# A change to a kernel

A Trainium2 kernel in raw Bass. Each change is traced through the code before it is run; then its result is given, and at the end why.

## The inputs

From the reference program:

~~~python
kernel_name = 'mk_vit_tower_d1_tok_img256_r4_1b7fe9'
~~~

The reference program's inputs, by name, type and shape:

~~~text
x: float32 [16, 64, 128, 64]
L0_tok_W: float32 [64, 1152]
L0_attn_Wk: float32 [64, 64]
L0_attn_Wq: float32 [64, 64]
L0_attn_Wv: float32 [64, 64]
L0_attn_Wlr: float32 [64, 1]
L0_attn_blr: float32 [1]
L0_attn_Ws: float32 [2, 64, 64]
L0_attn_bs: float32 [2, 64]
L0_ffn_route_id: int32 [64]
L0_ffn_Wi: float32 [128, 64]
L0_ffn_bi: float32 [128]
L0_ffn_Wr: float32 [2, 16, 128, 128]
L0_ffn_br: float32 [2, 16, 128]
L0_ffn_Ws: float32 [2, 1, 128, 128]
L0_ffn_bs: float32 [2, 1, 128]
L0_ffn_Wo: float32 [64, 128]
L0_ffn_bo: float32 [64]
~~~

## The kernel

This version passes the check below. Parts that the changes do not touch are left out, as marked.

~~~python
from contextlib import ExitStack
import numpy as np
import concourse.bass as bass
from concourse import mybir
F32 = mybir.dt.float32
I32 = mybir.dt.int32
ALU = mybir.AluOpType
ACT = mybir.ActivationFunctionType
AX = mybir.AxisListType
B, C, T, V = 16, 64, 128, 64
D = 64
PATCH, STRIDE = 16, 8
NP = T // STRIDE
NJ = NP // 2
COLS = NJ * V
TILES = COLS // 128
HALF = STRIDE // 2
HID, EXPERTS, LAYERS = 128, 16, 2
GROUPS = 4
GV = V // GROUPS
GC = NP * GV
XW = 2 * D + 1
WE = HID + 1
LR, WD, MAX_ALR, ADAM_EPS, LN_EPS = 1e-3, 0.01, 0.1, 1e-8, 1e-5
PACK = [
# ... lines 26 to 32 left out
AT = {}
# ... lines 34 to 37 left out
PACKED = _at
EVEN = [(0, f) for f in range(0, 9, 2)] + [(1, f) for f in range(2, 8, 2)]
ODD = [(0, f) for f in range(1, 9, 2)] + [(1, f) for f in range(1, 9, 2)]
ROUNDS = len(EVEN)
SUMS = 1 + ROUNDS.bit_length() - 1
TAIL_SUMS = SUMS + 1
def dft(part, f, k):
    a = 2 * np.pi * f * k / PATCH
    return (np.cos(a) if part == 0 else -np.sin(a)) / np.sqrt(PATCH)
# ... lines 47 to 49 left out
        for parity, (part, f) in enumerate((EVEN[n], ODD[n])):
# ... lines 51 to 56 left out
FRONT = 4
def steps(eng, lag, unroll, step, front=FRONT, done=0, end=B):
    for i in range(done, front):
        step(i, i % unroll)
    with eng.Fori(0, (end - front) // unroll) as n:
        for k in range(unroll):
            step(n * unroll + front + k, (front + k) % unroll)
    for i in range(end, B + lag):
        step(i, i % unroll)
def real(c, n=B):
    return not isinstance(c, int) or 0 <= c < n
def since(c, first):
    return not isinstance(c, int) or c >= first
def tower(nc, x, tokw, pack, experts, route, out):
    ctx = ExitStack()
    with ctx:
        def sb(name, shape, dt=F32):
            return ctx.enter_context(nc.sbuf_tensor(name, shape, dt))
        def sem(name):
            return ctx.enter_context(nc.semaphore(name))
        hT = sb("hT", [128, B * COLS])
        xT = sb("xT", [128, B * COLS])
        rows = sb("rows", [128, B * TILES * 2 * XW])
        W = sb("W", [128, PACKED])
        w = {n: W[:, a:b] for n, (a, b) in AT.items()}
        tokw_sb = xT[:, 0:2 * ROUNDS * (D + HALF + 1)]
        freq_w = tokw_sb[:, 0:2 * ROUNDS * D].rearrange("p (f a o) -> p f a o", a=1, o=D)
        coef = tokw_sb[:, 2 * ROUNDS * D:].rearrange("p (f k a) -> p f k a", k=HALF + 1, a=1)
        p_at = tokw_sb.shape[1]
        terms = xT[:, p_at:p_at + 2 * ROUNDS * HALF * D].rearrange("p (n s k o) -> p n s k o", n=ROUNDS, s=2, o=D)
        t_at = p_at + 2 * ROUNDS * HALF * D
        tails = xT[:, t_at:t_at + 2 * ROUNDS * D].rearrange("p (f o) -> p f o", o=D)
        patch_w = sb("patch_w", [128, HALF, 3, D])
        patch_end = sb("patch_end", [128, 2 * D])
        z_w = sb("z_w", [128, 2, 128])
        d_w = sb("d_w", [128, 128])
        r_w = sb("r_w", [128, 128])
        n1_bd = sb("n1_bd", [128, 128])
        logit = sb("logit", [128, B * TILES * 2])
        alr = sb("alr", [128, B * TILES * 2, 1])
# ... lines 97 to 103 left out
        route_sb = sb("route_sb", [1, B * GROUPS], I32)
        route_f = sb("route_f", [1, 4, B * GROUPS])
        route_ix = sb("route_ix", [1, B * GROUPS], I32)
        arena = sb("arena", [128, 14 * 1024])
        at = [0]
        def scratch(*shape):
            n = int(np.prod(shape))
            a = arena[:, at[0]:at[0] + n]
            at[0] += n
            if len(shape) == 2:
                return a.rearrange("p (a b) -> p a b", b=shape[1])
            if len(shape) == 3:
                return a.rearrange("p (a b c) -> p a b c", b=shape[1], c=shape[2])
            return a
        xb = scratch(2, 2 * NJ, HALF * V)
        odd_s = scratch(2, COLS)
        h_new, cen, sq, xh, xlr = (scratch(2, COLS) for _ in range(5))
        at[0] = 0
        s0, c0, s1, c1, dd, dz0 = (scratch(2, COLS) for _ in range(6))
        dzt = scratch(2, 2 * TILES, 2 * D)
        at[0] = 0
        p0, p1, hs, y1 = (scratch(2, COLS) for _ in range(4))
        h2 = scratch(2, NJ, 2 * V)
        at[0] = 0
        x2 = scratch(2, NJ, 2 * V)
        outs = scratch(2, NP * D)
        hid0, hid1 = (scratch(NP * V) for _ in range(2))
        cen2, sq2, xh2 = (scratch(NP, D) for _ in range(3))
        hidF = scratch(2, NP, 2 * V)
        resid = rows[:, 0:B // 2 * NP * D]
        e0 = B // 2 * NP * D
        e1 = e0 + LAYERS * (EXPERTS + 1) * WE
        wr = rows[:, e0:e1].rearrange("p (l e n) -> p l e n", l=LAYERS, n=WE)
        e2 = e1 + LAYERS * 2 * GROUPS * WE
        assert e2 <= B * TILES * 2 * XW
        wuse = rows[:, e1:e2].rearrange("p (l s n) -> p l s n", l=LAYERS, n=WE)
        rows3 = rows[:, :].rearrange("p (t n) -> p t n", n=XW)
        bank = [ctx.enter_context(nc.psum_tensor(f"bank{n}", [128, COLS], F32)) for n in range(8)]
        def by(ap, n):
            return ap.rearrange("p (a n) -> p a n", n=n)
        x_in = [sem("x_in0"), sem("x_in1")]
        w_in, tokw_in, wr_in, route_in = sem("w_in"), sem("tokw_in"), sem("wr_in"), sem("route_in")
        zeroed, folded, setup_pe, setup_act, setup_pool = (
            sem(n) for n in ("zeroed", "folded", "setup_pe", "setup_act", "setup_pool"))
        odd_done, even_done, odd_out, added, turned, summed, centred, squared = (
            sem(n) for n in ("odd_done", "even_done", "odd_out", "added", "turned", "summed",
                             "centred", "squared"))
        sq_summed, rooted, rate_done, normed, in_rows, xlr_done, logit_done, back_turned, stored = (
            sem(n) for n in ("sq_summed", "rooted", "rate_done", "normed", "in_rows", "xlr_done",
                             "logit_done", "back_turned", "stored"))
        kept = sem("kept")
        alr_t, alr_done, tail_done = sem("alr_t"), sem("alr_done"), sem("tail_done")
        z0_done, d_done, z1_done, s0_done, t0_done, s1_done, t1_done = (
            sem(n) for n in ("z0_done", "d_done", "z1_done", "s0_done", "t0_done", "s1_done", "t1_done"))
        m0_done, c0_done, m1_done, c1_done, ss_done, dd_done, dz1_done = (
            sem(n) for n in ("m0_done", "c0_done", "m1_done", "c1_done", "ss_done", "dd_done", "dz1_done"))
        back_done, dy_done, dz0_done, s0t_done, s0t_out, dz1t_done, dz1t_out, dz0t_done, dz0t_out = (
            sem(n) for n in ("back_done", "dy_done", "dz0_done", "s0t_done", "s0t_out", "dz1t_done",
                             "dz1t_out", "dz0t_done", "dz0t_out"))
        gw_done, learn_pe, learn_dve = sem("gw_done"), sem("learn_pe"), sem("learn_dve")
        rz0_done, rq_done, rz1_done, p0_done, p1_done, hs_done, y1_done, h2_done = (
            sem(n) for n in ("rz0_done", "rq_done", "rz1_done", "p0_done", "p1_done", "hs_done",
                             "y1_done", "h2_done"))
# ... lines 167 to 176 left out
        P_ODD, P_EVEN, P_H, P_X, P_W = bank[0:2], bank[2], bank[3], bank[5], bank[7]
        A_Z0, A_Z1, A_D, A_BACK, A_S0T, A_DZ1T, A_DZ0T, A_G = bank
        R_Z0, R_Q, R_Z1, R_T = bank[0:2], bank[2:4], bank[4], bank[5:7]
        E_O, E_X, E_H = bank[0:2], bank[2:4], bank[4:8]
        xs = x.rearrange("b c (m h t) v -> b h c m (t v)", h=2, t=HALF)
        out_rows = out.rearrange("b (v n) d -> (b v) (n d)", n=NP)
        def cols(tensor, c, n=COLS):
            return tensor[:, bass.ds(c * n, n)]
        def h2_of(k):
            return h2[:, k // 2].rearrange("p j (b v) -> p b j v", b=2)[:, k % 2]
        block = ctx.enter_context(nc.Block())
        @block.sync
        def _(sp):
            def load_x(i, k):
                if since(i, 2):
                    sp.wait_ge(even_done, i - 1)
                for h in range(2):
                    sp.dma_start(xb[64 * h:64 * h + 64, k], xs[bass.ds(i, 1), h].rearrange("o c m n -> c (o m) n")
                                 ).then_inc(x_in[k], 16)
            sp.dma_start(tokw_sb, tokw).then_inc(tokw_in, 16)
            load_x(0, 0)
            sp.dma_start(W[:, :], pack).then_inc(w_in, 16)
            load_x(1, 1)
            sp.dma_start(route_sb[:], route).then_inc(route_in, 16)
            with sp.Fori(1, B // 2) as n:
                for k in range(2):
                    load_x(2 * n + k, k)
            sp.wait_ge(gw_done, B)
            sp.dma_start(rows[:, e0:e1], experts).then_inc(wr_in, 16)
            def store(p, s, row):
                sp.wait_ge(out_added, 2 * p + 2)
                sp.dma_start(out_rows[bass.ds(row, 128), :], outs[:, s]).then_inc(out_dma[s], 16)
            with sp.Fori(0, B // 4) as n:
                for s in range(2):
                    store(2 * n + s, s, n * 256 + s * 128)
            for s in range(2):
                sp.wait_ge(out_dma[s], 16 * (B // 4))
        @block.tensor
        def _(pe):
            mm, tr = nc.tensor.matmul, nc.tensor.transpose
            pe.wait_ge(w_in, 16)
            mm(P_W[:, 0:64], w["wkt_dd"][0:64], w["w0_dd"][0:64], start=True, stop=True)
            mm(P_W[:, 64:128], w["wkt_dd"][0:64], w["w1_dd"][0:64], start=True, stop=True).then_inc(setup_pe, 1)
            pe.wait_ge(folded, SUMS + 2)
            def tokenize(i, k):
                k = k % 2
                if real(i):
                    pe.wait_ge(x_in[k], 16 * (i - k) + 32)
                    if since(i, 2):
                        pe.wait_ge(added, i - 1)
                    xm = xb[:, k].rearrange("p (j o) (t v) -> p j o t v", o=2, t=HALF)
                    for t in (0, HALF - 1, *range(1, HALF - 1)):
                        lhs = patch_w[:, t, 0:2].rearrange("p a b -> p (a b)")
                        if t < HALF - 1:
                            last = mm(P_ODD[k][:, :], lhs, xm[:, :, 1, t], start=(t == 0), stop=(t == HALF - 2))
                        else:
                            mm(P_ODD[k][:, 0:COLS - V], lhs, xm[:, 0:NJ - 1, 1, t], start=False, stop=False,
                               skip_group_check=True)
                            mm(P_ODD[k][:, COLS - V:], patch_end[:, :], xm[:, NJ - 1, 1, t], start=False,
                               stop=False, skip_group_check=True)
                    last.then_inc(odd_done, 1)
                if real(i - 1):
                    pe.wait_ge(added, i)
                    if since(i, 2):
                        pe.wait_ge(centred, i - 1)
                    for t in range(TILES):
                        last = tr(P_H[:, 128 * t:128 * t + 128], h_new[:, 1 - k, 128 * t:128 * t + 128], w["ident"])
                    last.then_inc(turned, 1)
                if real(i - 2):
                    pe.wait_ge(normed, i - 1)
                    if since(i, 3):
                        pe.wait_ge(stored, i - 2)
                    for t in range(TILES):
                        last = tr(P_X[:, 128 * t:128 * t + 128], xh[:, k, 128 * t:128 * t + 128], w["ident"])
                    last.then_inc(back_turned, 1)
                if real(i):
                    if since(i, 1):
                        pe.wait_ge(odd_out, i)
                    for t in range(HALF):
                        last = mm(P_EVEN[:, :], patch_w[:, t, 1:3].rearrange("p a b -> p (a b)"),
                                  xm[:, :, 0, t], start=(t == 0), stop=(t == HALF - 1))
                    last.then_inc(even_done, 1)
            steps(pe, 1, 2, tokenize)
            pe.wait_ge(added, B)
            pe.wait_ge(setup_pool, 1)
            def learn(i, k):
                other = 1 - k
                if real(i):
                    pe.wait_ge(stored, i + 1)
                    if since(i, 1):
                        pe.wait_ge(t0_done, i)
                    mm(A_Z0[:, :], z_w[:, 0], cols(xT, i), start=True, stop=True).then_inc(z0_done, 1)
                if real(i - 1):
                    if since(i, 2):
                        pe.wait_ge(s0t_out, i - 1)
                    for t in range(TILES):
                        tile = slice(128 * t, 128 * t + 128)
                        last = tr(A_S0T[:, tile], s0[:, other, tile], w["ident"])
                    last.then_inc(s0t_done, 1)
                if real(i):
                    if since(i, 1):
                        pe.wait_ge(dd_done, i)
                    mm(A_D[:, :], d_w[:, :], cols(xT, i), start=True, stop=True).then_inc(d_done, 1)
                if real(i - 2):
                    pe.wait_ge(dz0_done, i - 1)
                    if since(i, 3):
                        pe.wait_ge(dz0t_out, i - 2)
                    for t in range(TILES):
                        tile = slice(128 * t, 128 * t + 128)
                        last = tr(A_DZ0T[:, tile], dz0[:, k, tile], w["ident"])
                    last.then_inc(dz0t_done, 1)
                if real(i):
                    if since(i, 1):
                        pe.wait_ge(t1_done, i)
                    mm(A_Z1[:, :], z_w[:, 1], cols(xT, i), start=True, stop=False)
                    pe.wait_ge(s0_done, i + 1)
                    mm(A_Z1[:, :], w["w1_bd"], s0[:, k], start=False, stop=True).then_inc(z1_done, 1)
                if real(i - 2):
                    pe.wait_ge(s0t_out, i - 1)
                    pe.wait_ge(dz0t_out, i - 1)
                    pe.wait_ge(dz1t_out, i - 1)
                    for t in range(2 * TILES):
                        first = isinstance(i, int) and i == 2 and t == 0
                        final = isinstance(i, int) and i == B + 1 and t == 2 * TILES - 1
                        last = mm(A_G[:, 0:XW], dzt[:, k, t], cols(rows, (i - 2) * 2 * TILES + t, XW),
                                  start=first, stop=final, skip_group_check=True)
                    last.then_inc(gw_done, 1)
                if real(i - 1):
                    pe.wait_ge(dz1_done, i)
                    if since(i, 2):
                        pe.wait_ge(dy_done, i - 1)
                    mm(A_BACK[:, :], w["w1t_bd"], c1[:, other], start=True, stop=True).then_inc(back_done, 1)
                    if since(i, 2):
                        pe.wait_ge(dz1t_out, i - 1)
                    for t in range(TILES):
                        tile = slice(128 * t, 128 * t + 128)
                        last = tr(A_DZ1T[:, tile], c1[:, other, tile], w["ident"])
                    last.then_inc(dz1t_done, 1)
# ... lines 315 to 324 left out
            mm(A_Z1[:, 129:130], w["spread1"], grad_s[:, 128:129], start=True, stop=True)
            pe.wait_ge(learn_dve, 2)
            mm(A_Z1[:, 0:64], w["grad0"], gradt_s[:, 0:64], start=True, stop=True)
            mm(A_Z1[:, 64:128], w["grad1"], gradt_s[:, 64:128], start=True, stop=True).then_inc(learn_pe, 1)
            pe.wait_ge(learn_dve, 8)
            mm(A_D[:, 0:D], w["wqt_dd"][0:64], params[0:64, 0:D], start=True, stop=True).then_inc(learn_pe, 1)
            pe.wait_ge(learn_dve, 12)
            def retrieve(i, k):
                other = 1 - k % 2
                if real(i):
                    if since(i, 2):
                        pe.wait_ge(p0_done, i - 1)
                    mm(R_Z0[k % 2][:, :], r_w[:, :], cols(xT, i), start=True, stop=True).then_inc(rz0_done, 1)
                    if since(i, 2):
                        pe.wait_ge(y1_done, i - 1)
                    mm(R_Q[k % 2][:, :], w["wq_bd"], cols(xT, i), start=True, stop=True).then_inc(rq_done, 1)
                if real(i - 1):
                    pe.wait_ge(y1_done, i)
                    if since(i, 2):
                        pe.wait_ge(p1_done, i - 1)
                    mm(R_Z1[:, :], n1_bd[:, :], y1[:, other], start=True, stop=True).then_inc(rz1_done, 1)
                if k % 2 == 1 and since(i, 3):
                    pe.wait_ge(h2_done, i - 1)
                    if since(i, 5):
                        pe.wait_ge(h2t_out, i - 3)
                    pair = ((k - 3) % 4) // 2
                    for q in range(2):
                        for j in range(NJ // 2):
                            last = tr(R_T[q][:, 128 * j:128 * j + 128], h2[:, pair, q * NJ // 2 + j], w["ident"])
                        last.then_inc(h2t_done, 1)
# ... lines 355 to 413 left out
        def _(act):
            f = nc.scalar.activation
            act.wait_ge(setup_pe, 1)
            act.wait_ge(zeroed, 1)
            for h in range(2):
                part = slice(64 * h, 64 * h + 64)
                last = f(z_w[part, :, 64 * h:64 * h + 64], by(P_W[part, 0:128], 64), ACT.Copy)
            last.then_inc(setup_act, 1)
            def tokenize(i, k):
                other = 1 - k
                if real(i - 1):
                    act.wait_ge(centred, i)
                    if since(i, 3):
                        act.wait_ge(sq_summed, i - 2)
                    f(sq[:, other], cen[:, other], ACT.Square).then_inc(squared, 1)
                if real(i - 2):
                    act.wait_ge(back_turned, i - 1)
                    f(cols(xT, i - 2), P_X[:, :], ACT.Copy).then_inc(stored, 1)
                if real(i - 1):
                    act.wait_ge(sq_summed, i)
                    f(stats[:, 2, other, 0:NJ], stats[:, 1, other, 0:NJ], ACT.Sqrt, bias=eps[:, 0:1], scale=1 / D
                      ).then_inc(rooted, 1)
                if real(i - 2):
                    act.wait_ge(normed, i - 1)
                    f(rows3[:, bass.ds((i - 2) * 2 * TILES, 2 * TILES), 0:D], by(xh[:, k], D), ACT.Copy
                      ).then_inc(in_rows, 1)
                if real(i):
                    act.wait_ge(even_done, i + 1)
                    if since(i, 2):
                        act.wait_ge(added, i - 1)
                    f(odd_s[0:64, k], P_EVEN[0:64, :], ACT.Copy)
                    f(odd_s[64:128, k, 0:COLS - V], P_EVEN[64:128, V:], ACT.Copy).then_inc(odd_out, 1)
            act.wait_ge(setup_pool, 1)
            steps(act, 1, 2, tokenize)
            def learn(i, k):
                other = 1 - k
                if real(i):
                    act.wait_ge(z0_done, i + 1)
                    if since(i, 2):
                        act.wait_ge(s0t_done, i - 1)
                        act.wait_ge(z1_done, i - 1)
                        act.wait_ge(c0_done, i - 1)
                        act.wait_ge(dz0_done, i - 1)
                        act.wait_ge(ss_done, i - 1)
                    f(s0[:, k], A_Z0[:, :], ACT.Silu, bias=w["b0_dd"]).then_inc(s0_done, 1)
                    f(c0[:, k], A_Z0[:, :], ACT.Tanh, bias=half_b[:, 0:1], scale=0.5).then_inc(t0_done, 1)
                if real(i - 1):
                    act.wait_ge(s0t_done, i)
                    f(rows3[:, bass.ds((i - 1) * 2 * TILES, 2 * TILES), D:2 * D], by(A_S0T[:, :], D), ACT.Copy
                      ).then_inc(s0t_out, 1)
                if real(i):
                    act.wait_ge(z1_done, i + 1)
                    if since(i, 2):
                        act.wait_ge(c1_done, i - 1)
                        act.wait_ge(dz1t_done, i - 1)
                    f(s1[:, k], A_Z1[:, :], ACT.Silu, bias=w["b1_dd"]).then_inc(s1_done, 1)
                    f(c1[:, k], A_Z1[:, :], ACT.Tanh, bias=half_b[:, 1:2], scale=0.5).then_inc(t1_done, 1)
            learn(0, 0)
            tokenize(B + 1, 1)
            act.wait_ge(logit_done, B)
            f(alr[:, :, 0], logit[:, :], ACT.Tanh, bias=half_b[:, 2:3], scale=0.5).then_inc(alr_t, 1)
            steps(act, 1, 2, learn, done=1)
            def retrieve(i, k):
                other = 1 - k
                if real(i):
                    act.wait_ge(rz0_done, i + 1)
                    if since(i, 2):
                        act.wait_ge(y1_done, i - 1)
                    f(p0[:, k], R_Z0[k][:, :], ACT.Silu, bias=params[:, 128:129]).then_inc(p0_done, 1)
                if real(i - 1):
                    act.wait_ge(rz1_done, i)
                    if since(i, 3):
                        act.wait_ge(hs_done, i - 2)
                    f(p1[:, other], R_Z1[:, :], ACT.Silu, bias=params[:, 129:130]).then_inc(p1_done, 1)
# ... lines 488 to 540 left out
        def _(dve):
            tt, stt, ts = nc.vector.tensor_tensor, nc.vector.scalar_tensor_tensor, nc.vector.tensor_scalar
            reduce = nc.vector.tensor_reduce
            def each(a):
                return a.rearrange("p (n o) -> p n o", o=1).to_broadcast([128, a.shape[1], D])
# ... lines 546 to 569 left out
            dve.wait_ge(route_step, 3)
            stt(route_f[:, 3], route_f[:, 0], float(EXPERTS), route_f[:, 1], ALU.is_lt, ALU.mult).then_inc(route_step, 1)
            dve.wait_ge(route_step, 4)
            tt(route_f[:, 1], route_f[:, 2], route_f[:, 3], ALU.mult).then_inc(route_step, 1)
            dve.wait_ge(route_step, 5)
            ts(route_ix[:], route_f[:, 1], -1.0, float(EXPERTS), ALU.mult, ALU.add).then_inc(route_step, 1)
            dve.wait_ge(setup_pool, 1)
            def tokenize(i, k):
                other = 1 - k
                if real(i - 1):
                    total, sq_total, root, rate = (stats[:, n, other, 0:NJ] for n in range(4))
                    tokens = by(P_H[:, :], D)
                    dve.wait_ge(turned, i)
                    if since(i, 3):
                        dve.wait_ge(centred, i - 2)
                    reduce(total, tokens, AX.X, ALU.add).then_inc(summed, 1)
                    dve.wait_ge(summed, i)
                    if since(i, 3):
                        dve.wait_ge(squared, i - 2)
                        dve.wait_ge(normed, i - 2)
                    stt(by(cen[:, other], D), each(total), -1 / D, tokens, ALU.mult, ALU.add).then_inc(centred, 1)
                if real(i - 2):
                    dve.wait_ge(xlr_done, i - 1)
                    reduce(cols(logit, i - 2, 2 * TILES), by(xlr[:, k], D), AX.X, ALU.add).then_inc(logit_done, 1)
                if real(i - 1):
                    dve.wait_ge(squared, i)
                    if since(i, 3):
                        dve.wait_ge(rooted, i - 2)
                    reduce(sq_total, by(sq[:, other], D), AX.X, ALU.add).then_inc(sq_summed, 1)
                    dve.wait_ge(rooted, i)
                    if since(i, 3):
                        dve.wait_ge(normed, i - 2)
                    nc.vector.reciprocal(rate, root).then_inc(rate_done, 1)
                    dve.wait_ge(rate_done, i)
                    dve.wait_ge(centred, i)
                    if since(i, 3):
                        dve.wait_ge(back_turned, i - 2)
                        dve.wait_ge(in_rows, i - 2)
                        dve.wait_ge(xlr_done, i - 2)
                    tt(by(xh[:, other], D), by(cen[:, other], D), each(rate), ALU.mult).then_inc(normed, 1)
                if real(i):
                    dve.wait_ge(odd_done, i + 1)
                    dve.wait_ge(odd_out, i + 1)
                    if since(i, 2):
                        dve.wait_ge(turned, i - 1)
                        dve.wait_ge(kept, i - 1)
                    tt(h_new[:, k], P_ODD[k][:, :], odd_s[:, k], ALU.add).then_inc(added, 1)
            steps(dve, 2, 2, tokenize)
            def learn(i, k):
                other = 1 - k
                def turned_out_of(src, c, half):
                    return tt(dzt[:, half[0], :, half[1] * D:(half[1] + 1) * D], by(src[:, :], D),
                              alr[:, bass.ds(c * 2 * TILES, 2 * TILES), :].to_broadcast([128, 2 * TILES, D]), ALU.mult)
                def twice_derivative(s, c, made, done):
                    stt(c[:, k], s[:, k], 1.0, c[:, k], ALU.subtract, ALU.mult).then_inc(made, 1)
                    dve.wait_ge(made, i + 1)
                    return stt(c[:, k], s[:, k], 1.0, c[:, k], ALU.add, ALU.subtract).then_inc(done, 1)
                if real(i - 2):
                    dve.wait_ge(dz0t_done, i - 1)
                    if since(i, 4):
                        dve.wait_ge(gw_done, i - 3)
                    turned_out_of(A_DZ0T, i - 2, (k, 0)).then_inc(dz0t_out, 1)
                if real(i):
                    dve.wait_ge(t0_done, i + 1)
                    twice_derivative(s0, c0, m0_done, c0_done)
                    dve.wait_ge(t1_done, i + 1)
                    twice_derivative(s1, c1, m1_done, c1_done)
                if real(i - 1):
                    dve.wait_ge(back_done, i)
                    dve.wait_ge(dz1_done, i)
                    stt(dd[:, other], A_BACK[:, :], 0.5, dd[:, other], ALU.mult, ALU.add).then_inc(dy_done, 1)
                if real(i):
                    dve.wait_ge(d_done, i + 1)
                    dve.wait_ge(ss_done, i + 1)
                    tt(dd[:, k], A_D[:, :], dd[:, k], ALU.add).then_inc(dd_done, 1)
                    dve.wait_ge(dd_done, i + 1)
                    dve.wait_ge(c1_done, i + 1)
                    tt(c1[:, k], dd[:, k], c1[:, k], ALU.mult).then_inc(dz1_done, 1)
                if real(i - 1):
                    dve.wait_ge(dz1t_done, i)
                    if since(i, 3):
                        dve.wait_ge(gw_done, i - 2)
                    turned_out_of(A_DZ1T, i - 1, (other, 1)).then_inc(dz1t_out, 1)
# ... lines 653 to 676 left out
            for h in range(2):
                part, at_h = slice(64 * h, 64 * h + 64), slice(64 * h, 64 * h + 64)
                nc.vector.tensor_copy(n1_bd[part, at_h], params[part, 64:128]).then_inc(learn_dve, 1)
            dve.wait_ge(learn_pe, 3)
            for h in range(2):
                part, at_h = slice(64 * h, 64 * h + 64), slice(64 * h, 64 * h + 64)
                nc.vector.tensor_copy(r_w[part, at_h], A_D[part, 0:D]).then_inc(learn_dve, 1)
            def retrieve(i, k):
                par = k % 2
                if real(i):
                    dve.wait_ge(rq_done, i + 1)
                    dve.wait_ge(p0_done, i + 1)
                    if since(i, 2):
                        dve.wait_ge(rz1_done, i - 1)
                        dve.wait_ge(h2_done, i - 1)
                    tt(y1[:, par], R_Q[par][:, :], p0[:, par], ALU.add).then_inc(y1_done, 1)
                if real(i - 1):
                    dve.wait_ge(hs_done, i)
                    dve.wait_ge(y1_done, i)
                    if since(i, 5):
                        dve.wait_ge(h2t_done, i - 4 + par)
                    tt(h2_of((k - 1) % 4), by(hs[:, 1 - par], V), by(y1[:, 1 - par], V), ALU.add).then_inc(h2_done, 1)
                if par == 1 and since(i, 3):
                    for q in range(2):
                        dve.wait_ge(h2t_done, i - 2 + q)
                        nc.vector.tensor_copy(cols(resid, i - 3 + q), R_T[q][:, :]).then_inc(h2t_out, 1)
            def tokens_of(i):
                return cols(resid, i // 2, NP * D).rearrange("p (n d) -> p n d", d=D)
            def sum_pair(i):
                if since(i, 2):
                    dve.wait_ge(centred2, i // 2)
                reduce(stats[:, 0, 0], tokens_of(i), AX.X, ALU.add).then_inc(summed2, 1)
# ... lines 709 to 713 left out
            def sum_squares(i):
                dve.wait_ge(squared2, i // 2 + 1)
                reduce(stats[:, 1, 0], sq2, AX.X, ALU.add).then_inc(sq_summed2, 1)
# ... lines 717 to 736 left out
            def route_experts(i, k):
                par = k % 2
                if par == 0 and real(i) and since(i, 2):
                    sum_pair(i)
                    centre_pair(i)
                if since(i, 4):
                    s = (k - par) // 2
                    if par == 0 and since(i, 8):
                        dve.wait_ge(out_dma[s], 4 * i - 16 - 8 * s)
                    dve.wait_ge(wo_done, i - 3)
                    if par == 0:
                        dve.wait_ge(biased, (i - 2) // 2)
                    tt(outs[:, s, par * COLS:(par + 1) * COLS], E_O[par][:, :], cols(resid, i - 4), ALU.add
                       ).then_inc(out_added, 1)
                if par == 0 and real(i) and since(i, 2):
                    sum_squares(i)
                    scale_pair(i)
            steps(dve, 4, 4, route_experts, 2 * FRONT)
        @block.gpsimd
        def _(pool):
            tt, ts = nc.gpsimd.tensor_tensor, nc.gpsimd.tensor_scalar
            def across(row, n):
                return row.rearrange("p (a d) -> p a d", a=1).to_broadcast([128, n, D])
            pool.wait_ge(tokw_in, 16)
            tt(tails, freq_w[:, :, 0], coef[:, :, HALF].to_broadcast([128, 2 * ROUNDS, D]), ALU.mult).then_inc(tail_done, 1)
            n = ROUNDS
            while n:
                pool.wait_ge(tail_done, 1 + (ROUNDS // n).bit_length() - 1)
                tt(tails[:, 0:n], tails[:, 0:n], tails[:, n:2 * n], ALU.add).then_inc(tail_done, 1)
                n //= 2
            for buffer in (z_w, r_w, n1_bd):
                last = nc.gpsimd.memset(buffer[:], 0.0)
            last.then_inc(zeroed, 1)
            nc.gpsimd.memset(eps[:], LN_EPS)
            nc.gpsimd.memset(odd_s[:, :, COLS - V:], 0.0)
            pool.wait_ge(w_in, 16)
            ts(half_b[:, 0:2], W[:, AT["b0_dd"][0]:AT["b1_dd"][1]], 0.5, 0.0, ALU.mult, ALU.add)
            ts(half_b[:, 2:3], w["blr"], 0.5, 0.0, ALU.mult, ALU.add)
            tt(d_w[:, :], w["wk_bd"], w["wv_bd"], ALU.subtract)
            for name in ("ws0", "ws1"):
                last = tt(w[name][:, 0:HID], w[name][:, 0:HID], w["ident"], ALU.add)
            last.then_inc(setup_pool, 1)
            nc.gpsimd.memset(rows3[:, :, 2 * D:], 1.0).then_inc(setup_pool, 1)
            def tokenize(i, k):
                other = 1 - k
                if real(i):
                    pool.wait_ge(added, i + 1)
                    nc.gpsimd.tensor_copy(cols(hT, i), h_new[:, k]).then_inc(kept, 1)
                if real(i - 1):
                    pool.wait_ge(normed, i)
                    if since(i, 3):
                        pool.wait_ge(logit_done, i - 2)
                    tt(by(xlr[:, other], D), by(xh[:, other], D), across(w["wlr_row"], NJ), ALU.mult).then_inc(xlr_done, 1)
            steps(pool, 1, 2, tokenize)
            def learn(i, k):
                other = 1 - k
                if real(i):
                    pool.wait_ge(s1_done, i + 1)
                    if since(i, 2):
                        pool.wait_ge(dz0_done, i - 1)
                    tt(dd[:, k], s0[:, k], s1[:, k], ALU.add).then_inc(ss_done, 1)
                if real(i - 1):
                    pool.wait_ge(dy_done, i)
                    pool.wait_ge(c0_done, i)
                    if since(i, 3):
                        pool.wait_ge(dz0t_done, i - 2)
                    tt(dz0[:, other], dd[:, other], c0[:, other], ALU.mult).then_inc(dz0_done, 1)
            steps(pool, 1, 2, learn)
            def retrieve(i, k):
                par = k % 2
                if real(i - 1):
                    pool.wait_ge(p1_done, i)
                    if since(i, 3):
                        pool.wait_ge(h2_done, i - 2)
                    tt(hs[:, 1 - par], cols(hT, i - 1), p1[:, 1 - par], ALU.add).then_inc(hs_done, 1)
            steps(pool, 1, 2, retrieve)
            pool.wait_ge(wr_in, 16)
            pool.wait_ge(route_step, 6)
            def route_experts(i, k):
                if real(i):
                    if since(i, 2):
                        pool.wait_ge(l2_done, 2 * i - 2)
                        pool.wait_ge(hF_ready, 2 * i - 2)
                    for g in range(GROUPS):
                        e = pool.value_load(route_ix[0:1, bass.ds(i * GROUPS + g, 1)], min_val=0, max_val=EXPERTS)
                        for l, name in enumerate(("ws0", "ws1")):
                            last = tt(wuse[:, l, k * GROUPS + g], wr[:, l, bass.ds(e, 1)].rearrange("p o n -> p (o n)"),
                                      w[name], ALU.add)
                    last.then_inc(wuse_ready, 1)
                if k % 2 == 1:
                    pool.wait_ge(centred2, (i + 1) // 2)
                    pair = cols(resid, (i - 1) // 2, NP * D).rearrange("p (n d) -> p n d", d=D)
                    tt(pair, pair, across(w["bo"], NP), ALU.add).then_inc(biased, 1)
            steps(pool, 0, 2, route_experts)
def packed(inputs):
    def f(name):
        return np.asarray(inputs[name])
    eye, zero = np.eye(64, dtype=np.float32), np.zeros((64, 64), np.float32)
    def bd(a):
        return np.block([[a, zero], [zero, a]])
    def down(a):
        return np.concatenate([a, a], 0)
# ... lines 839 to 842 left out
    parts = {
# ... lines 844 to 848 left out
        "wlr_row": np.tile(wlr.T, (128, 1)),
        "blr": np.tile(f("L0_attn_blr")[None, :], (128, 1)),
# ... lines 851 to 854 left out
        "wot": f("L0_ffn_Wo").T, "bo": np.tile(f("L0_ffn_bo")[None, :], (128, 1)),
# ... lines 856 to 859 left out
def kernel(**inputs):
# ... lines 861 to 865 left out
    wr, br = np.asarray(inputs["L0_ffn_Wr"]), np.asarray(inputs["L0_ffn_br"])
    experts = np.zeros((HID, LAYERS, EXPERTS + 1, WE), wr.dtype)
# ... lines 868 to 877 left out
    args = [nc.dram_tensor(n, a.shape, mybir.dt.from_np(a.dtype), kind="ExternalInput").ap()
            for n, a in arrays.items()]
    out = nc.dram_tensor("out", (B, V * NP, D), F32, kind="ExternalOutput").ap()
# ... lines 881 to 884 left out
~~~

## The check

Each version is built for the chip and then run in the instruction-level simulator with its race detector on. The run must end, and the outputs must be finite and agree with the reference within bounds. A version can fail by a data race, a semaphore race, a deadlock, NaN or inf, wrong values, a read of memory that it has not written, or a refusal by the build. The simulator fills memory that was never written with NaN and refuses most reads of bytes that still belong to an earlier tile. The race detector takes semaphore waits and drains, with what follows from them, as order. Queue order serves between TensorE's matmuls and transposes, except in the row-tile case below; on another engine it does not order a compute instruction's write after an earlier compute instruction's read, whatever the distance. It also counts as data races, when nothing orders them, two engines on one PSUM bank and 32-partition quadrant, reads included; two matmuls from different row tiles of one tiling mode into one bank and quadrant; and two Pool instructions in which different Q7 cores both read or both write the same 16 partitions, the cores being counted from each operand's start partition. A wait on an engine's compute instruction covers its earlier compute instructions. Most reads of SBUF or PSUM bytes last written under another tensor's name are refused, padding included.

## Change 1, to the kernel above

~~~diff
--- before.py
+++ after.py
@@ -3,6 +3,7 @@
 import concourse.bass as bass
 from concourse import mybir
 F32 = mybir.dt.float32
+F32R = mybir.dt.float32r
 I32 = mybir.dt.int32
 ALU = mybir.AluOpType
 ACT = mybir.ActivationFunctionType
@@ -75,22 +76,23 @@
         def sem(name):
             return ctx.enter_context(nc.semaphore(name))
         hT = sb("hT", [128, B * COLS])
-        xT = sb("xT", [128, B * COLS])
-        rows = sb("rows", [128, B * TILES * 2 * XW])
+        x_hi = sb("x_hi", [128, B * COLS], F32R)
+        x_lo = sb("x_lo", [128, B * COLS], F32R)
+        rows = sb("rows", [128, B * COLS])
         W = sb("W", [128, PACKED])
         w = {n: W[:, a:b] for n, (a, b) in AT.items()}
-        tokw_sb = xT[:, 0:2 * ROUNDS * (D + HALF + 1)]
+        tokw_sb = hT[:, 0:2 * ROUNDS * (D + HALF + 1)]
         freq_w = tokw_sb[:, 0:2 * ROUNDS * D].rearrange("p (f a o) -> p f a o", a=1, o=D)
         coef = tokw_sb[:, 2 * ROUNDS * D:].rearrange("p (f k a) -> p f k a", k=HALF + 1, a=1)
         p_at = tokw_sb.shape[1]
-        terms = xT[:, p_at:p_at + 2 * ROUNDS * HALF * D].rearrange("p (n s k o) -> p n s k o", n=ROUNDS, s=2, o=D)
+        terms = hT[:, p_at:p_at + 2 * ROUNDS * HALF * D].rearrange("p (n s k o) -> p n s k o", n=ROUNDS, s=2, o=D)
         t_at = p_at + 2 * ROUNDS * HALF * D
-        tails = xT[:, t_at:t_at + 2 * ROUNDS * D].rearrange("p (f o) -> p f o", o=D)
+        tails = hT[:, t_at:t_at + 2 * ROUNDS * D].rearrange("p (f o) -> p f o", o=D)
         patch_w = sb("patch_w", [128, HALF, 3, D])
         patch_end = sb("patch_end", [128, 2 * D])
-        z_w = sb("z_w", [128, 2, 128])
-        d_w = sb("d_w", [128, 128])
-        r_w = sb("r_w", [128, 128])
+        key_value = hT[:, t_at + tails.shape[1] * D:][:, 0:128]
+        z_w = sb("z_w", [128, 2, 2, 128], F32R)
+        d_w, q_w, r_w = (sb(n, [128, 2, 128], F32R) for n in ("d_w", "q_w", "r_w"))
         n1_bd = sb("n1_bd", [128, 128])
         logit = sb("logit", [128, B * TILES * 2])
         alr = sb("alr", [128, B * TILES * 2, 1])
@@ -104,7 +106,7 @@
         route_sb = sb("route_sb", [1, B * GROUPS], I32)
         route_f = sb("route_f", [1, 4, B * GROUPS])
         route_ix = sb("route_ix", [1, B * GROUPS], I32)
-        arena = sb("arena", [128, 14 * 1024])
+        arena = sb("arena", [128, 13 * 1024])
         at = [0]
         def scratch(*shape):
             n = int(np.prod(shape))
@@ -117,10 +119,12 @@
             return a
         xb = scratch(2, 2 * NJ, HALF * V)
         odd_s = scratch(2, COLS)
-        h_new, cen, sq, xh, xlr = (scratch(2, COLS) for _ in range(5))
+        h_new, cen, xh = (scratch(2, COLS) for _ in range(3))
+        sq, xlr = scratch(COLS), scratch(COLS)
         at[0] = 0
         s0, c0, s1, c1, dd, dz0 = (scratch(2, COLS) for _ in range(6))
         dzt = scratch(2, 2 * TILES, 2 * D)
+        factors = scratch(2, 2 * TILES, XW)
         at[0] = 0
         p0, p1, hs, y1 = (scratch(2, COLS) for _ in range(4))
         h2 = scratch(2, NJ, 2 * V)
@@ -130,14 +134,12 @@
         hid0, hid1 = (scratch(NP * V) for _ in range(2))
         cen2, sq2, xh2 = (scratch(NP, D) for _ in range(3))
         hidF = scratch(2, NP, 2 * V)
-        resid = rows[:, 0:B // 2 * NP * D]
-        e0 = B // 2 * NP * D
-        e1 = e0 + LAYERS * (EXPERTS + 1) * WE
-        wr = rows[:, e0:e1].rearrange("p (l e n) -> p l e n", l=LAYERS, n=WE)
+        resid = rows
+        e1 = LAYERS * (EXPERTS + 1) * WE
+        wr = hT[:, 0:e1].rearrange("p (l e n) -> p l e n", l=LAYERS, n=WE)
         e2 = e1 + LAYERS * 2 * GROUPS * WE
-        assert e2 <= B * TILES * 2 * XW
-        wuse = rows[:, e1:e2].rearrange("p (l s n) -> p l s n", l=LAYERS, n=WE)
-        rows3 = rows[:, :].rearrange("p (t n) -> p t n", n=XW)
+        assert e2 <= B * COLS
+        wuse = hT[:, e1:e2].rearrange("p (l s n) -> p l s n", l=LAYERS, n=WE)
         bank = [ctx.enter_context(nc.psum_tensor(f"bank{n}", [128, COLS], F32)) for n in range(8)]
         def by(ap, n):
             return ap.rearrange("p (a n) -> p a n", n=n)
@@ -151,7 +153,9 @@
         sq_summed, rooted, rate_done, normed, in_rows, xlr_done, logit_done, back_turned, stored = (
             sem(n) for n in ("sq_summed", "rooted", "rate_done", "normed", "in_rows", "xlr_done",
                              "logit_done", "back_turned", "stored"))
-        kept = sem("kept")
+        hi_stored, x_out, ones_set = sem("hi_stored"), sem("x_out"), sem("ones_set")
+        kept, split_done = sem("kept"), sem("split_done")
+        pool_split = sem("pool_split")
         alr_t, alr_done, tail_done = sem("alr_t"), sem("alr_done"), sem("tail_done")
         z0_done, d_done, z1_done, s0_done, t0_done, s1_done, t1_done = (
             sem(n) for n in ("z0_done", "d_done", "z1_done", "s0_done", "t0_done", "s1_done", "t1_done"))
@@ -201,8 +205,8 @@
             with sp.Fori(1, B // 2) as n:
                 for k in range(2):
                     load_x(2 * n + k, k)
-            sp.wait_ge(gw_done, B)
-            sp.dma_start(rows[:, e0:e1], experts).then_inc(wr_in, 16)
+            sp.wait_ge(hs_done, -(-e1 // COLS))
+            sp.dma_start(hT[:, 0:e1], experts).then_inc(wr_in, 16)
             def store(p, s, row):
                 sp.wait_ge(out_added, 2 * p + 2)
                 sp.dma_start(out_rows[bass.ds(row, 128), :], outs[:, s]).then_inc(out_dma[s], 16)
@@ -214,6 +218,10 @@
         @block.tensor
         def _(pe):
             mm, tr = nc.tensor.matmul, nc.tensor.transpose
+            def product(out, weight, i, stop=True):
+                mm(out, weight[1], cols(x_hi, i), start=True, stop=False)
+                mm(out, weight[0], cols(x_lo, i), start=False, stop=False)
+                return mm(out, weight[0], cols(x_hi, i), start=False, stop=stop)
             pe.wait_ge(w_in, 16)
             mm(P_W[:, 0:64], w["wkt_dd"][0:64], w["w0_dd"][0:64], start=True, stop=True)
             mm(P_W[:, 64:128], w["wkt_dd"][0:64], w["w1_dd"][0:64], start=True, stop=True).then_inc(setup_pe, 1)
@@ -259,13 +267,14 @@
             steps(pe, 1, 2, tokenize)
             pe.wait_ge(added, B)
             pe.wait_ge(setup_pool, 1)
+            pe.wait_ge(split_done, 1)
             def learn(i, k):
                 other = 1 - k
                 if real(i):
                     pe.wait_ge(stored, i + 1)
                     if since(i, 1):
                         pe.wait_ge(t0_done, i)
-                    mm(A_Z0[:, :], z_w[:, 0], cols(xT, i), start=True, stop=True).then_inc(z0_done, 1)
+                    product(A_Z0[:, :], [z_w[:, part, 0] for part in range(2)], i).then_inc(z0_done, 1)
                 if real(i - 1):
                     if since(i, 2):
                         pe.wait_ge(s0t_out, i - 1)
@@ -276,7 +285,7 @@
                 if real(i):
                     if since(i, 1):
                         pe.wait_ge(dd_done, i)
-                    mm(A_D[:, :], d_w[:, :], cols(xT, i), start=True, stop=True).then_inc(d_done, 1)
+                    product(A_D[:, :], [d_w[:, part] for part in range(2)], i).then_inc(d_done, 1)
                 if real(i - 2):
                     pe.wait_ge(dz0_done, i - 1)
                     if since(i, 3):
@@ -288,17 +297,18 @@
                 if real(i):
                     if since(i, 1):
                         pe.wait_ge(t1_done, i)
-                    mm(A_Z1[:, :], z_w[:, 1], cols(xT, i), start=True, stop=False)
+                    product(A_Z1[:, :], [z_w[:, part, 1] for part in range(2)], i, stop=False)
                     pe.wait_ge(s0_done, i + 1)
                     mm(A_Z1[:, :], w["w1_bd"], s0[:, k], start=False, stop=True).then_inc(z1_done, 1)
                 if real(i - 2):
                     pe.wait_ge(s0t_out, i - 1)
+                    pe.wait_ge(x_out, i - 1)
                     pe.wait_ge(dz0t_out, i - 1)
                     pe.wait_ge(dz1t_out, i - 1)
                     for t in range(2 * TILES):
                         first = isinstance(i, int) and i == 2 and t == 0
                         final = isinstance(i, int) and i == B + 1 and t == 2 * TILES - 1
-                        last = mm(A_G[:, 0:XW], dzt[:, k, t], cols(rows, (i - 2) * 2 * TILES + t, XW),
+                        last = mm(A_G[:, 0:XW], dzt[:, k, t], factors[:, k, t],
                                   start=first, stop=final, skip_group_check=True)
                     last.then_inc(gw_done, 1)
                 if real(i - 1):
@@ -328,16 +338,16 @@
             mm(A_Z1[:, 64:128], w["grad1"], gradt_s[:, 64:128], start=True, stop=True).then_inc(learn_pe, 1)
             pe.wait_ge(learn_dve, 8)
             mm(A_D[:, 0:D], w["wqt_dd"][0:64], params[0:64, 0:D], start=True, stop=True).then_inc(learn_pe, 1)
-            pe.wait_ge(learn_dve, 12)
+            pe.wait_ge(learn_dve, 14)
             def retrieve(i, k):
                 other = 1 - k % 2
                 if real(i):
                     if since(i, 2):
                         pe.wait_ge(p0_done, i - 1)
-                    mm(R_Z0[k % 2][:, :], r_w[:, :], cols(xT, i), start=True, stop=True).then_inc(rz0_done, 1)
+                    product(R_Z0[k % 2][:, :], [r_w[:, part] for part in range(2)], i).then_inc(rz0_done, 1)
                     if since(i, 2):
                         pe.wait_ge(y1_done, i - 1)
-                    mm(R_Q[k % 2][:, :], w["wq_bd"], cols(xT, i), start=True, stop=True).then_inc(rq_done, 1)
+                    product(R_Q[k % 2][:, :], [q_w[:, part] for part in range(2)], i).then_inc(rq_done, 1)
                 if real(i - 1):
                     pe.wait_ge(y1_done, i)
                     if since(i, 2):
@@ -417,26 +427,25 @@
             act.wait_ge(zeroed, 1)
             for h in range(2):
                 part = slice(64 * h, 64 * h + 64)
-                last = f(z_w[part, :, 64 * h:64 * h + 64], by(P_W[part, 0:128], 64), ACT.Copy)
+                last = f(z_w[part, 0, :, 64 * h:64 * h + 64], by(P_W[part, 0:128], 64), ACT.Copy)
             last.then_inc(setup_act, 1)
             def tokenize(i, k):
                 other = 1 - k
                 if real(i - 1):
                     act.wait_ge(centred, i)
-                    if since(i, 3):
-                        act.wait_ge(sq_summed, i - 2)
-                    f(sq[:, other], cen[:, other], ACT.Square).then_inc(squared, 1)
+                    if since(i, 2):
+                        act.wait_ge(sq_summed, i - 1)
+                    f(sq, cen[:, other], ACT.Square).then_inc(squared, 1)
                 if real(i - 2):
                     act.wait_ge(back_turned, i - 1)
-                    f(cols(xT, i - 2), P_X[:, :], ACT.Copy).then_inc(stored, 1)
+                    f(cols(x_hi, i - 2), P_X[:, :], ACT.Copy).then_inc(hi_stored, 1)
                 if real(i - 1):
                     act.wait_ge(sq_summed, i)
                     f(stats[:, 2, other, 0:NJ], stats[:, 1, other, 0:NJ], ACT.Sqrt, bias=eps[:, 0:1], scale=1 / D
                       ).then_inc(rooted, 1)
                 if real(i - 2):
                     act.wait_ge(normed, i - 1)
-                    f(rows3[:, bass.ds((i - 2) * 2 * TILES, 2 * TILES), 0:D], by(xh[:, k], D), ACT.Copy
-                      ).then_inc(in_rows, 1)
+                    f(cols(rows, i - 2), xh[:, k], ACT.Copy).then_inc(in_rows, 1)
                 if real(i):
                     act.wait_ge(even_done, i + 1)
                     if since(i, 2):
@@ -459,8 +468,9 @@
                     f(c0[:, k], A_Z0[:, :], ACT.Tanh, bias=half_b[:, 0:1], scale=0.5).then_inc(t0_done, 1)
                 if real(i - 1):
                     act.wait_ge(s0t_done, i)
-                    f(rows3[:, bass.ds((i - 1) * 2 * TILES, 2 * TILES), D:2 * D], by(A_S0T[:, :], D), ACT.Copy
-                      ).then_inc(s0t_out, 1)
+                    if since(i, 3):
+                        act.wait_ge(gw_done, i - 2)
+                    f(factors[:, other, :, D:2 * D], by(A_S0T[:, :], D), ACT.Copy).then_inc(s0t_out, 1)
                 if real(i):
                     act.wait_ge(z1_done, i + 1)
                     if since(i, 2):
@@ -468,10 +478,14 @@
                         act.wait_ge(dz1t_done, i - 1)
                     f(s1[:, k], A_Z1[:, :], ACT.Silu, bias=w["b1_dd"]).then_inc(s1_done, 1)
                     f(c1[:, k], A_Z1[:, :], ACT.Tanh, bias=half_b[:, 1:2], scale=0.5).then_inc(t1_done, 1)
+                if real(i - 1):
+                    f(factors[:, other, :, 0:D], by(cols(rows, i - 1), D), ACT.Copy).then_inc(x_out, 1)
             learn(0, 0)
             tokenize(B + 1, 1)
             act.wait_ge(logit_done, B)
             f(alr[:, :, 0], logit[:, :], ACT.Tanh, bias=half_b[:, 2:3], scale=0.5).then_inc(alr_t, 1)
+            act.wait_ge(ones_set, 1)
+            act.wait_ge(in_rows, B)
             steps(act, 1, 2, learn, done=1)
             def retrieve(i, k):
                 other = 1 - k
@@ -573,6 +587,11 @@
             tt(route_f[:, 1], route_f[:, 2], route_f[:, 3], ALU.mult).then_inc(route_step, 1)
             dve.wait_ge(route_step, 5)
             ts(route_ix[:], route_f[:, 1], -1.0, float(EXPERTS), ALU.mult, ALU.add).then_inc(route_step, 1)
+            dve.wait_ge(setup_act, 1)
+            for h in range(2):
+                part, at_h = slice(64 * h, 64 * h + 64), slice(64 * h, 64 * h + 64)
+                last = tt(z_w[part, 1, :, at_h], by(P_W[part, 0:128], 64), z_w[part, 0, :, at_h], ALU.subtract)
+            last.then_inc(split_done, 1)
             dve.wait_ge(setup_pool, 1)
             def tokenize(i, k):
                 other = 1 - k
@@ -590,12 +609,12 @@
                     stt(by(cen[:, other], D), each(total), -1 / D, tokens, ALU.mult, ALU.add).then_inc(centred, 1)
                 if real(i - 2):
                     dve.wait_ge(xlr_done, i - 1)
-                    reduce(cols(logit, i - 2, 2 * TILES), by(xlr[:, k], D), AX.X, ALU.add).then_inc(logit_done, 1)
+                    reduce(cols(logit, i - 2, 2 * TILES), by(xlr, D), AX.X, ALU.add).then_inc(logit_done, 1)
                 if real(i - 1):
                     dve.wait_ge(squared, i)
                     if since(i, 3):
                         dve.wait_ge(rooted, i - 2)
-                    reduce(sq_total, by(sq[:, other], D), AX.X, ALU.add).then_inc(sq_summed, 1)
+                    reduce(sq_total, by(sq, D), AX.X, ALU.add).then_inc(sq_summed, 1)
                     dve.wait_ge(rooted, i)
                     if since(i, 3):
                         dve.wait_ge(normed, i - 2)
@@ -607,6 +626,9 @@
                         dve.wait_ge(in_rows, i - 2)
                         dve.wait_ge(xlr_done, i - 2)
                     tt(by(xh[:, other], D), by(cen[:, other], D), each(rate), ALU.mult).then_inc(normed, 1)
+                if real(i - 2):
+                    dve.wait_ge(hi_stored, i - 1)
+                    tt(cols(x_lo, i - 2), P_X[:, :], cols(x_hi, i - 2), ALU.subtract).then_inc(stored, 1)
                 if real(i):
                     dve.wait_ge(odd_done, i + 1)
                     dve.wait_ge(odd_out, i + 1)
@@ -680,7 +702,11 @@
             dve.wait_ge(learn_pe, 3)
             for h in range(2):
                 part, at_h = slice(64 * h, 64 * h + 64), slice(64 * h, 64 * h + 64)
-                nc.vector.tensor_copy(r_w[part, at_h], A_D[part, 0:D]).then_inc(learn_dve, 1)
+                nc.vector.tensor_copy(r_w[part, 0, at_h], A_D[part, 0:D]).then_inc(learn_dve, 1)
+            dve.wait_ge(learn_dve, 12)
+            for h in range(2):
+                part, at_h = slice(64 * h, 64 * h + 64), slice(64 * h, 64 * h + 64)
+                tt(r_w[part, 1, at_h], A_D[part, 0:D], r_w[part, 0, at_h], ALU.subtract).then_inc(learn_dve, 1)
             def retrieve(i, k):
                 par = k % 2
                 if real(i):
@@ -764,19 +790,24 @@
                 pool.wait_ge(tail_done, 1 + (ROUNDS // n).bit_length() - 1)
                 tt(tails[:, 0:n], tails[:, 0:n], tails[:, n:2 * n], ALU.add).then_inc(tail_done, 1)
                 n //= 2
-            for buffer in (z_w, r_w, n1_bd):
-                last = nc.gpsimd.memset(buffer[:], 0.0)
+            for buffer in (z_w[:].bitcast(F32), r_w[:].bitcast(F32), n1_bd[:]):
+                last = nc.gpsimd.memset(buffer, 0.0)
             last.then_inc(zeroed, 1)
             nc.gpsimd.memset(eps[:], LN_EPS)
             nc.gpsimd.memset(odd_s[:, :, COLS - V:], 0.0)
             pool.wait_ge(w_in, 16)
             ts(half_b[:, 0:2], W[:, AT["b0_dd"][0]:AT["b1_dd"][1]], 0.5, 0.0, ALU.mult, ALU.add)
             ts(half_b[:, 2:3], w["blr"], 0.5, 0.0, ALU.mult, ALU.add)
-            tt(d_w[:, :], w["wk_bd"], w["wv_bd"], ALU.subtract)
+            tt(key_value, w["wk_bd"], w["wv_bd"], ALU.subtract).then_inc(pool_split, 1)
+            nc.gpsimd.tensor_copy(q_w[:, 0], w["wq_bd"]).then_inc(pool_split, 1)
+            pool.wait_ge(pool_split, 1)
+            nc.gpsimd.tensor_copy(d_w[:, 0], key_value).then_inc(pool_split, 1)
+            pool.wait_ge(pool_split, 3)
+            tt(q_w[:, 1], w["wq_bd"], q_w[:, 0], ALU.subtract)
+            tt(d_w[:, 1], key_value, d_w[:, 0], ALU.subtract)
             for name in ("ws0", "ws1"):
                 last = tt(w[name][:, 0:HID], w[name][:, 0:HID], w["ident"], ALU.add)
             last.then_inc(setup_pool, 1)
-            nc.gpsimd.memset(rows3[:, :, 2 * D:], 1.0).then_inc(setup_pool, 1)
             def tokenize(i, k):
                 other = 1 - k
                 if real(i):
@@ -784,10 +815,12 @@
                     nc.gpsimd.tensor_copy(cols(hT, i), h_new[:, k]).then_inc(kept, 1)
                 if real(i - 1):
                     pool.wait_ge(normed, i)
-                    if since(i, 3):
-                        pool.wait_ge(logit_done, i - 2)
-                    tt(by(xlr[:, other], D), by(xh[:, other], D), across(w["wlr_row"], NJ), ALU.mult).then_inc(xlr_done, 1)
+                    if since(i, 2):
+                        pool.wait_ge(logit_done, i - 1)
+                    tt(by(xlr, D), by(xh[:, other], D), across(w["wlr_row"], NJ), ALU.mult).then_inc(xlr_done, 1)
             steps(pool, 1, 2, tokenize)
+            pool.wait_ge(normed, B)
+            nc.gpsimd.memset(factors[:, :, :, 2 * D:], 1.0).then_inc(ones_set, 1)
             def learn(i, k):
                 other = 1 - k
                 if real(i):
@@ -811,6 +844,7 @@
                     tt(hs[:, 1 - par], cols(hT, i - 1), p1[:, 1 - par], ALU.add).then_inc(hs_done, 1)
             steps(pool, 1, 2, retrieve)
             pool.wait_ge(wr_in, 16)
+            pool.wait_ge(hs_done, B)
             pool.wait_ge(route_step, 6)
             def route_experts(i, k):
                 if real(i):
~~~

### Trace

1. The diff in order.
   - `F32R` is named. `xT` becomes `x_hi` and `x_lo`, and `rows` shrinks to B*COLS.
   - The token table, `terms` and `tails` move to `hT`, joined by `key_value`.
   - `z_w`, `d_w`, `q_w`, `r_w` get a hi and a lo part. The arena falls to 13*1024, `sq` and `xlr` become single, and `factors` is new.
   - `wr` and `wuse` move to `hT`, and `resid = rows`.
   - New semaphores: `hi_stored`, `x_out`, `ones_set`, `split_done`, `pool_split`.
   - SP: the experts load waits on `hs_done`. PE: `product`, `split_done`, `x_out`, and `learn_dve` 14. ACT: hi copy, `rows` copy, `factors` writes. DVE: the z split, x_lo, the r split. Pool: weight splits, single xlr, ones memset, `hs_done` B.

2. Space. COLS is 512 and TILES is 4. Per partition, `xT` 32768 B plus `rows` 66048 B become three tensors of 32768 B, so 512 B less. The arena drops 4096 B. The weights add 1024 (`z_w`) + 512 + 512 + 1024 (`q_w`) = 3072 B. The net is 1536 B smaller than before.

3. Arena in floats.
   - Tokenize: xb 8192, odd_s to 9216, h_new/cen/xh to 12288, sq and xlr to 13312, exactly 13*1024.
   - Learn: six pairs to 6144, dzt to 8192, factors 2*8*129 = 2064 to 10256.
   - Route: hidF runs 9216..13312, again the exact end. All fit.

4. The table in `hT`. tokw_sb is 16*69 = 1104, terms end at 5200, tails at 6224, key_value at 6352, below 8192. Can Pool's `tensor_copy(cols(hT, i), h_new[:, k])` overwrite something still being read? It waits `added`, i + 1. DVE's added follows `setup_pool` 1 and PE's odd matmuls, which follow `folded`. The `setup_pool` increment comes after Pool's reads of key_value and tails, so the same-engine write-after-read at chunk 12 (6144..6656) has a semaphore chain. Some fold lines are left out; the full `folded` wait stands between them and this write.

5. Pool splits. `key_value` brings pool_split to 1, the `q_w` copy to 2, the `d_w[:, 0]` copy (after wait 1) to 3, and both subtractions wait 3. PE waits `setup_pool` 1, incremented later on Pool. Only one `setup_pool` increment remains, and every printed wait asks for 1.

6. z_w. The memset covers both parts through a float32 bitcast of the same tensor. ACT waits `zeroed` and writes hi. DVE waits `setup_act` and writes lo from P_W (one PSUM operand, one SBUF). Does bank 7 collide? ACT's reads end before DVE's begin, and PE reaches A_G only after `split_done` 1. ACT's setup needs only setup_pe and zeroed, so there is no cycle.

7. x_hi and x_lo. In iteration i ACT reads P_X after back_turned i-1. DVE waits hi_stored i-1, reads bank 5 and raises `stored`. PE's next transpose in iteration i waits stored i-2, the previous chunk. For i=3 that is stored 1, produced at DVE iteration 2. Could it hang? At iteration i DVE needs hi_stored i-1, ACT needs back_turned i-1, and PE needs normed i-1 and stored i-2, both from DVE iteration i-1. ACT's step before it needs centred i and sq_summed i-1, both earlier. There is no cycle.

8. Final trips. DVE iteration 17 waits hi_stored 16, from ACT's `tokenize(B + 1, 1)` after `learn(0, 0)`. ACT's learn(0) needs z0_done 1 and z1_done 1, whose PE waits include stored 1, split_done and s0_done 1, all reachable. The lines where PE calls learn and the last tokenize are left out. Bank 5 becomes A_DZ1T, and PE writes it after dz1_done 1, which DVE issues after stored 16.

9. Single sq and xlr. ACT overwrites sq in iteration i after sq_summed i-1, the read of the previous chunk. Pool overwrites xlr after logit_done i-1. At i=2 both wait for 1, at i=16 for 15. DVE makes logit_done i-1 before normed i from xlr_done i-1, so the waits can be met.

10. The ones memset writes single columns within 8192..10256, a span that covers odd_s, h_new and cen[0]'s first 16 columns. Pool waits `normed` B. DVE's normed 16 follows added 16 (odd_s reads), turned 16 (PE reads of h_new) and squared 16. Is Pool's own last read of h_new, kept 16, ordered before the write? Queue order does not serve. But in DVE iteration 16 the logit reduce waits `xlr_done` 15, incremented in Pool iteration 15 after kept 16, and normed 16 follows. That closes it.

11. factors. ACT waits `ones_set` 1 and `in_rows` B before steps from i=1, so its overlap with tokenize scratch and its reads of its own rows writes are ordered. For i=3 chunk 2 reuses slot 0 after gw_done 1, for i=16 chunk 15 uses slot 1 after gw_done 14. PE in iteration i waits s0t_out and x_out i-1 for chunk i-2, slot k. Column 128 comes from the memset through ones_set and s0t_out. gw_done i-2 belongs to PE iteration i-1, which asks ACT for nothing later than s0_done i, from ACT's iteration i-1, so no deadlock. The shape [128,129] matches A_G[:, 0:129].

12. rows as resid. ACT's last read is x_out 16, waited by PE before gw_done 16, ahead of the learn_pe chain that DVE waits for (its middle lines are left out). DVE writes resid later.

13. r_w. The count reached 12 with the hi copies. DVE waits 12, two subtractions make 14, and PE waits 14 before R_Q reuses bank 2. The lo off-diagonals were zeroed.

14. Experts in `hT`. e1 = 2*17*129 = 4386, so the wait is hs_done 9. Chunks 0..8 cover 4608 columns, and later Pool reads start at 4608. wuse spans 4386..6450, still read in retrieve, but Pool waits `hs_done` B and `wr_in` 16 before writing it. The assert holds at 6450.

15. Arithmetic. `product` sums lo*hi, hi*lo, hi*hi with start on the first only. The dropped lo*lo term is tiny. A_Z1 keeps its group open with stop=False until the fp32 matmul, one group in its bank. How float32r rounds on a write, and whether the builder admits each use, the Trainium skill does not say; this remains a risk.

16. Weighing. No fault was found. The riskiest access is the ones memset over live tokenize scratch, closed by `pool.wait_ge(normed, B)` with DVE's `xlr_done` wait. What remains is the builder's view of float32r and the left-out lines. The forecast is that the version passes.

Verdict before the run: it passes the check (chance of passing: 83 in 100).

### Result

The version passed the check.

## Why change 1 passed

A near version was refused by the build:

~~~text
AssertionError: memset: ap has dtype dt.float32r, which MEMSET cannot write (the compiler back end fails NEFF generation with NCC_IXCG864, an ISA check); memset a float32 bitcast of the access pattern instead, ap.bitcast(dt.float32), which fills it with the constant's float32 bits (a float32r matmul truncates the low 12 mantissa bits of whatever the tile holds)
  line 915, in kernel: tower(nc, *args, out)
  line 781, in tower: @block.gpsimd
  line 794, in _: last = nc.gpsimd.memset(buffer[:], 0.0)
~~~

From that version to this one:

~~~diff
--- before.py
+++ after.py
@@ -791,6 +791,6 @@
                 tt(tails[:, 0:n], tails[:, 0:n], tails[:, n:2 * n], ALU.add).then_inc(tail_done, 1)
                 n //= 2
-            for buffer in (z_w, r_w, n1_bd):
-                last = nc.gpsimd.memset(buffer[:], 0.0)
+            for buffer in (z_w[:].bitcast(F32), r_w[:].bitcast(F32), n1_bd[:]):
+                last = nc.gpsimd.memset(buffer, 0.0)
             last.then_inc(zeroed, 1)
             nc.gpsimd.memset(eps[:], LN_EPS)
~~~

The place most easily broken is the zero fill. The change makes `z_w` and `r_w` float32r, and neither is written whole by its later writers. ACT, the DVE split and the DVE copies write only the diagonal 64-column halves, so the off-diagonal zeros in both the hi and lo parts come from Pool's memset alone.

The builder's message gives the rule: MEMSET cannot write an access pattern of dtype float32r. The near version ran `nc.gpsimd.memset(buffer[:], 0.0)` over `(z_w, r_w, n1_bd)`, and the build stopped on that line. The loop met `z_w` first, so `z_w` is the likely operand named; `r_w` would fall under the same rule.

The passing version fills `z_w[:].bitcast(F32)` and `r_w[:].bitcast(F32)`. The bytes and the tensors are the same, and a float32 zero is all-zero bits, so the truncation that the message mentions changes nothing. `n1_bd` stays F32 and needs no bitcast. `zeroed` is still incremented by the last memset, and ACT waits for it.

`d_w` and `q_w` need no fill, since Pool writes both of their parts in full. The message also says that the compiler back end fails the direct memset with NCC_IXCG864; that was not run here beyond the builder's assertion.

On a chip. No chip run of this version is shown, and a pass in the simulator leaves that open.

The trace in hindsight. The forecast was right. The recounted totals stand: 1536 B saved, arena end 13312, `e1` 4386, `e2` 6450, `learn_dve` 14.

Step 6 read the line that decides the near version, "The memset covers both parts through a float32 bitcast", but took it only as coverage and did not ask whether Pool may memset float32r. Step 15 left float32r legality open as a general doubt. The result settles that the build admits the float32r writes, subtractions and matmuls used, and that the values stay within bounds; it does not give the rounding rule. Steps 10, 11 and 14 closed the main reuse hazards from printed waits. Steps 4, 8 and 12 rested partly on left-out lines.

To carry over. When a change retypes a buffer to float32r, check every memset that fills it: MEMSET cannot write the float32r access pattern itself (a float32 bitcast of it passes), and the regions that no later instruction writes must still be covered by the fill.
